# A change to a kernel

A Trainium2 kernel in raw Bass. Each change is traced through the code before it is run; then its result is given, and at the end why.

## The inputs

From the reference program:

~~~python
kernel_name = 'mk_lm_tower_d2_tok_ids768_r4_8aaa90'
~~~

The reference program's inputs, by name, type and shape:

~~~text
x: int32 [8, 512]
L0_tok_wte: float32 [50257, 192]
L0_tok_W_proj: float32 [512, 192]
L0_tok_ln_w: float32 [192]
L0_tok_ln_b: float32 [192]
L0_tok_W_val: float32 [512, 192]
L0_tok_W_out: float32 [192, 512]
L0_tok_trace0: float32 [8, 64, 64]
L0_attn_W_qkv: float32 [192, 576]
L0_attn_W_proj: float32 [192, 192]
L0_attn_b_proj: float32 [192]
L0_attn_proj_mat: float32 [44, 16]
L0_ffn_phi: float32 [192, 64, 1]
L0_ffn_scale: float32 [1]
L0_ffn_w1: float32 [64, 192, 768]
L0_ffn_b1: float32 [64, 768]
L0_ffn_w2: float32 [64, 768, 192]
L0_ffn_b2: float32 [64, 192]
L1_attn_w_qkv: float32 [192, 576]
L1_attn_b_qkv: float32 [576]
L1_attn_w_proj: float32 [192, 192]
L1_attn_b_proj: float32 [192]
L1_ffn_ln1_g: float32 [192]
L1_ffn_ln1_b: float32 [192]
L1_ffn_qkv_w: float32 [192, 576]
L1_ffn_qkv_b: float32 [576]
L1_ffn_proj_w: float32 [192, 192]
L1_ffn_proj_b: float32 [192]
L1_ffn_ln2_g: float32 [192]
L1_ffn_ln2_b: float32 [192]
L1_ffn_gate_w: float32 [192, 8]
L1_ffn_w1: float32 [8, 192, 768]
L1_ffn_b1: float32 [8, 768]
L1_ffn_w2: float32 [8, 768, 192]
L1_ffn_b2: float32 [8, 192]
~~~

## The kernel

This version passes the check below. Parts that the changes do not touch are left out, as marked.

~~~python
import concourse.bass as bass
from concourse import mybir
F32 = mybir.dt.float32
BF16 = mybir.dt.bfloat16
I32 = mybir.dt.int32
U32 = mybir.dt.uint32
ALU = mybir.AluOpType
ACT = mybir.ActivationFunctionType
AX = mybir.AxisListType
RED = bass.bass_isa.ReduceOp
P = 128
B, S, D = 8, 512, 192
T = S // P
NT = B * T
DC = 96
NC = D // DC
TH, TD = 8, 64
NH, HD = 12, 16
NG, HG = 3, 4
NF = 44
NE, HID = 64, 768
NX = 8
KH = HID // P
MAGIC = 12582912.0
EPS = 1e-5
IDENT = 8
TR = 2 * P
# ... lines 28 to 35 left out
RW = HEAD + D
SLOT = 4 * (2 * HID + KH * D)
GE, RING = 4, 3
EXPERT = HID + HH + KH * D
H_AT, X_AT, C_AT = 0, 24576, 49152
R_AT = C_AT + 6144
E_AT = R_AT + 8 * SLOT
END = 207872
# ... lines 44 to 65 left out
class Link:
    def __init__(self, eng, sem, base=0):
        self.eng, self.sem, self.base, self.n = eng, sem, base, 0
    def __call__(self, ins):
        self.n += 1
        ins.then_inc(self.sem, 1)
        self.eng.wait_ge(self.sem, self.base + self.n)
# ... lines 73 to 96 left out
class Signal:
    def __init__(self, nc, name, per=1, credit=0):
        self.sem, self.per, self.credit = SEMS.new(nc, name), per, credit
    def start(self, eng):
        if self.credit:
            eng.sem_inc(self.sem, self.credit)
    def wait(self, eng, b, k):
        eng.wait_ge(self.sem, b * self.per + (k + self.credit))
# ... lines 105 to 109 left out
    link(v.scalar_tensor_tensor(out=work, in0=dm, scalar=h / 2.0, in1=dm, op0=ALU.mult, op1=ALU.mult))
# ... lines 111 to 117 left out
    m.ps = nc.alloc_psum_tensor("ps", [P, 8, 512], F32).ap()
    c = Cut(m.arena, C_AT, R_AT)
    m.H = Cut(m.arena, H_AT, X_AT)(P, [B, T, D])
    m.X = Cut(m.arena, X_AT, C_AT)(P, [B, T, D])
    m.ident = c(P, [P])
    m.identb = c(P, [P], BF16)
    m.ST = c(P, [B, T, 6])
    m.mean = c(P, [B, T])
# ... lines 126 to 137 left out
def embed_and_trace(nc, m, io):
# ... lines 139 to 152 left out
    ps = m.ps
    sem = lambda name: SEMS.new(nc, name)
    s_idx, s_w, s_lw, s_const = sem("idx_loaded"), sem("tok_weights_loaded"), sem("tok_ln_loaded"), sem("constants_set")
    s_rows = [nc.alloc_semaphore(f"rows_gathered{b}") for b in range(B)]
    m.ident_set = s_const
# ... lines 158 to 163 left out
    s_lk, s_h, s_hc, s_l3, s_sk = (sem(n) for n in (
        "embed_chain", "h_product", "h_stored", "embed_chain3", "embed_stats_chain"))
    with nc.Block(no_gpsimd_drain=True) as block:
# ... lines 167 to 178 left out
        def _(pool):
            pool.memset(m.ident, 0.0).then_inc(s_const, 1)
# ... lines 181 to 190 left out
            pool.tensor_copy(m.identb, m.ident).then_inc(s_const, 1)
# ... lines 192 to 198 left out
        def _(v):
# ... lines 200 to 210 left out
            def rows(b):
# ... lines 212 to 221 left out
                v.tensor_tensor(QN[j], QN[j], lnb[:, None, :].to_broadcast([P, T, D]), ALU.add).then_inc(s_qn, 1)
# ... lines 223 to 254 left out
        def _(act):
# ... lines 256 to 261 left out
            def part(b):
# ... lines 263 to 265 left out
                act.activation(TS[j], ps[:, j, 0:2 * D].rearrange("p (u d) -> p u d", u=2),
                               ACT.Copy).then_inc(s_ts, 1)
                for c in range(NC):
                    act.wait_ge(s_qt, 2 * b + c + 1)
                    act.activation(QT[:, c, b, :, 1:P + 1], ps[0:DC, 2 + c, :].rearrange("p (t q) -> p t q", t=T),
                                   ACT.Copy).then_inc(s_qtc, 1)
# ... lines 272 to 344 left out
def layer_norm_constants(nc, m, name):
    s_chain, s_var, s_std = (SEMS.new(nc, f"{name}_{n}") for n in ("chain", "var", "std"))
    st = m.ST.rearrange("p b t s -> p (b t) s")
    flat = lambda a: a.rearrange("p b t -> p (b t)")
    dm, work, var, mean, rstd = flat(m.wk[0]), flat(m.wk[1]), flat(m.var), flat(m.mean), flat(m.rstd)
# ... lines 350 to 354 left out
    def scalar(act):
        act.wait_ge(s_var, 1)
        act.wait_ge(s_chain, 6)
        act.activation(work, var, ACT.Sqrt, bias=m.eps, scale=1.0 / D).then_inc(s_std, 1)
    return vector, scalar
def linear_attention(nc, m, io):
# ... lines 361 to 363 left out
    g2 = Cut(m.arena, R_AT, END)
# ... lines 365 to 374 left out
    XN = g1(P, [T, D])
    zrow, mask, little = g1(P, [2 * RW]), g1(2 * NF, [2, HD]), g1(P, [1])
    gmax, nstab = m.sc[:, 0:1], m.sc[:, 1:2]
    ps, xts = m.ps, io.la_xt
    sem = lambda name: SEMS.new(nc, name)
# ... lines 380 to 438 left out
        for at, w, bank, to in ((0, D + FH, 0, 0), (D + FH, FH, 1, D)):
# ... lines 440 to 450 left out
    xn, xt, xc, kp, kd = S1("rows_normed"), S1("rows_turned"), S1("rows_turned_copied"), \
        S1("k_products", T, T + 1), S1("k_features", T, 2)
    s_lk, s_mx, s_gm, s_ns = (sem(f"la_{n}") for n in ("k_chain", "row_max", "global_max", "guard_ready"))
    s_xs = [sem(f"la_turned_rows{j}_stored") for j in range(2)]
    with nc.Block(no_gpsimd_drain=True) as block:
        @block.vector
        def _(v):
            xn.start(v)
            kd.start(v)
            def norm(b):
                xt.wait(v, b, 0)
                for t in range(T):
                    ins = v.tensor_scalar(XN[:, t, :], m.H[:, bass.ds(b, 1), t, :].rearrange("p o d -> p (o d)"),
                                          m.mean[:, bass.ds(b, 1), t], m.rstd[:, bass.ds(b, 1), t],
                                          ALU.subtract, ALU.mult)
                ins.then_inc(xn.sem, 1)
# ... lines 467 to 483 left out
            v.tensor_reduce(gmax, MX, AX.XY, ALU.max).then_inc(s_mx, 1)
# ... lines 485 to 491 left out
        def _(act):
# ... lines 493 to 495 left out
            with act.Fori(0, B // 2) as i:
                for j in range(2):
# ... lines 498 to 501 left out
                    act.activation(XTs[j], ps[0:DC, 4:6, :], ACT.Copy).then_inc(xc.sem, 1)
        @block.sync
        def _(sp):
            with sp.Fori(0, B // 2) as i:
                for j in range(2):
                    b = 2 * i + j
                    xc.wait(sp, b, 1)
                    sp.dma_start(xts[bass.ds(b, 1)].rearrange("o p c s -> (o p) c s"), XTs[j]).then_inc(s_xs[j], 16)
# ... lines 510 to 512 left out
        def _(pe):
            xt.start(pe)
            kp.start(pe)
            def turn(b):
                xn.wait(pe, b, 1)
                xc.wait(pe, b, 0)
                for c in range(NC):
                    for t in range(T):
                        ins = pe.transpose(ps[0:DC, 4 + c, t * P:(t + 1) * P], XN[:, t, c * DC:(c + 1) * DC], m.ident)
                ins.then_inc(xt.sem, 1)
            def batch(b, j, ahead):
                xc.wait(pe, b, 1)
# ... lines 525 to 541 left out
    with nc.Block(no_gpsimd_drain=True) as block:
        @block.sync
        def _(sp):
            with sp.Fori(0, B // 2) as i:
                for j in range(2):
                    b = 2 * i + j
                    prev(sp, vp, i, j)
                    sp.dma_start(XTs[j], xts[bass.ds(b, 1)].rearrange("o p c s -> (o p) c s")).then_inc(xl[j], 16)
        @block.scalar
        def _(act):
            for s in (ke, kvs):
                s.start(act)
            def exp(b):
                keys = KD[:, bass.ds(b, 1), :, :].rearrange("p o t f -> p (o t f)")
                act.activation(keys, keys, ACT.Exp, bias=nstab).then_inc(ke.sem, 1)
            def store(b, j):
                kv.wait(act, b, 1)
                kvt.wait(act, b, 0)
                act.activation(KVs, ps[0:6 * HW, 2 + 2 * j:4 + 2 * j, 0:FH], ACT.Copy).then_inc(kvs.sem, 1)
# ... lines 561 to 605 left out
        def _(pe):
            for s in (vp, kv, kvt):
                s.start(pe)
            def turn(b):
                kvs.wait(pe, b, 1)
                kvb.wait(pe, b, 0)
                for a in range(6):
                    w = 6 * HW
                    ins = pe.transpose(ps[0:2 * NF, 6 + a // 3, a % 3 * w:(a % 3 + 1) * w],
                                       KVs[:, a // 3, a % 3 * 2 * NF:(a % 3 + 1) * 2 * NF], m.ident[0:w, 0:w])
                ins.then_inc(kvt.sem, 1)
# ... lines 617 to 652 left out
    with nc.Block(no_gpsimd_drain=True) as block:
        @block.sync
        def _(sp):
            with sp.Fori(0, B // 2) as i:
                for j in range(2):
                    b = 2 * i + j
                    prev(sp, qp, i, j)
                    sp.dma_start(XTs[j], xts[bass.ds(b, 1)].rearrange("o p c s -> (o p) c s")).then_inc(xq[j], 16)
                    prev(sp, num, i, j)
                    sp.dma_start(KX[j].rearrange("p w a k d -> p (w a k d)"),
                                 KVA[:, bass.ds(b, 1)].rearrange("p o w a k d -> p (o w a k d)")).then_inc(xk[j], 16)
        @block.vector
        def _(v):
# ... lines 666 to 668 left out
            def chain(b, link, t):
# ... lines 670 to 679 left out
                v.tensor_tensor(QD[j].rearrange("p (g h f) -> p g h f", g=2, h=6), features(t), by_head(dg[j]),
                                ALU.subtract).then_inc(qd.sem, 1)
            def normalise(b, half):
                rows = slice(0, P if half == 0 else D - P)
                num.wait(v, b, half + 1)
                v.reciprocal(RD[rows], ps[rows, 6, :]).then_inc(s_rd, 1)
# ... lines 686 to 717 left out
        def _(act):
            for s in (qe, qc):
                s.start(act)
            with act.Fori(0, B // 2) as i:
                for j in range(2):
                    b = 2 * i + j
                    prev(act, num, i, j)
                    for t in range(T + 1):
                        if t < T:
                            qd.wait(act, b, t + 1)
                            act.activation(QD[t % 2], QD[t % 2], ACT.Exp).then_inc(qe.sem, 1)
                        if t:
                            qt.wait(act, b, t)
                            act.activation(Q1T[j][:, :, (t - 1) * P:t * P].rearrange("p (g a) q -> p g a q", g=2),
                                           ps[0:2 * NF, 4:6, 0:3 * P].rearrange("p g (a q) -> p g a q", a=3),
                                           ACT.Identity, bias=little[0:2 * NF]).then_inc(qc.sem, 1)
        @block.tensor
        def _(pe):
            for s in (qp, qt, num, pr):
                s.start(pe)
            def turn(b, t):
                qe.wait(pe, b, t + 1)
                qc.wait(pe, b, t)
                for a in range(6):
                    ins = pe.transpose(ps[0:2 * NF, 4 + a // 3, a % 3 * P:(a % 3 + 1) * P],
                                       QD[t % 2][:, a * 2 * NF:(a + 1) * 2 * NF], m.ident)
                ins.then_inc(qt.sem, 1)
# ... lines 745 to 757 left out
            def project(b):
                ot.wait(pe, b, 2)
                for t in range(T):
                    to = ps[:, 6 + t // 2, t % 2 * D:(t % 2 + 1) * D]
                    pe.matmul(to, OT[:, 0, t * P:(t + 1) * P], Wp[:, 0, :], start=True, stop=False)
                    ins = pe.matmul(to, OT[0:D - P + 1, 1, t * P:(t + 1) * P], Wp[0:D - P + 1, 1, :],
                                    start=False, stop=True)
                ins.then_inc(pr.sem, 1)
            def batch(b, i, j, behind, last_behind):
                pe.wait_ge(xq[j], 16 * (i + 1))
                products(pe, b, j, 0, 0, qd, qp)
                if behind:
                    turn(b - 1, 3)
# ... lines 771 to 776 left out
                turn(b, 0)
                products(pe, b, j, 2, 0, qd, qp)
                turn(b, 1)
# ... lines 780 to 782 left out
                turn(b, 2)
            batch(0, 0, 0, False, False)
            batch(1, 0, 1, True, False)
            with pe.Fori(1, B // 2) as i:
                for j in range(2):
                    batch(2 * i + j, i, j, True, True)
            turn(B - 1, 3)
# ... lines 790 to 793 left out
            project(B - 1)
def ring_load(sp, m, io, B1, g, part):
    r = g % RING
    w = slice(0, HID + HH) if part == 0 else slice(HID + HH, EXPERT)
    for q in range(GE):
        sp.dma_start(m.EW[:, GE * r + q, w], io.sm_w[GE * g + q][:, w]).then_inc(m.ring[r], 16)
    if part == 0:
        sp.dma_start(B1[r], io.sm_b1[GE * g:GE * g + GE, :]).then_inc(m.ring[r], 16)
RING_LOAD = 16 * (2 * GE + 1)
def soft_moe(nc, m, io):
    g1 = Cut(m.arena, X_AT, C_AT)
    g2 = Cut(m.arena, R_AT + 4 * RING * GE * EXPERT, END)
# ... lines 806 to 812 stand in the diff
    ones, pick = g3(DC, [DC]), g3(GE, [GE, 32])
    XSs = [g3(P, [2, GE, 32]), g1(P, [2, GE, 32])]
# ... lines 815 to 824 stand in the diff
    ps = m.ps
    sem = lambda name: SEMS.new(nc, name)
    ln_v, ln_s = layer_norm_constants(nc, m, "sm_ln")
    s_w, s_sq, s_sum, s_nr, s_ch, s_n = (sem(f"sm_{n}") for n in (
        "weights_loaded", "phi_squared", "phi_summed", "phi_norm", "prep_chain", "row_norms"))
    with nc.Block(no_gpsimd_drain=True) as block:
        @block.sync
        def _(sp):
            sp.dma_start(phi, io.sm_phi.rearrange("(c p) n o -> p c (n o)", c=NC)).then_inc(s_w, 16)
            sp.dma_start(scale, io.sm_scale.partition_broadcast(DC)).then_inc(s_w, 16)
            sp.dma_start(b2, io.sm_b2).then_inc(s_w, 16)
        @block.vector
        def _(v):
            ln_v(v)
            l = Link(v, s_ch)
# ... lines 840 to 843 left out
            v.tensor_tensor(phisq, phi, phi, ALU.mult).then_inc(s_sq, 1)
# ... lines 845 to 847 left out
            l(v.reciprocal(nrm, nrm))
            l(v.tensor_tensor(r2, m.rstd, nrm, ALU.mult))
            v.wait_ge(s_nr, 1)
            l(v.tensor_scalar(phisq[:, 0, :], phisq[:, 0, :], 1e-12, None, ALU.max))
            l(v.reciprocal(phisq[:, 0, :], phisq[:, 0, :]))
            l(v.tensor_scalar(phisq[:, 0, :], phisq[:, 0, :], scale, None, ALU.mult))
            for c in range(NC):
                ins = v.tensor_tensor(phi[:, c, :], phi[:, c, :], phisq[:, 0, :], ALU.mult)
            l(ins)
        @block.scalar
        def _(act):
# ... lines 859 to 861 left out
            act.activation(phisq[:, 0, :], ps[0:DC, 0, 0:NE], ACT.Sqrt).then_inc(s_nr, 1)
        @block.tensor
        def _(pe):
            pe.wait_ge(s_sq, 1)
            pe.wait_ge(s_ch, 1)
            for c in range(NC):
                ins = pe.matmul(ps[0:DC, 0, 0:NE], ones, phisq[:, c, :], start=(c == 0), stop=(c == NC - 1))
            ins.then_inc(s_sum, 1)
    S1 = lambda n: Signal(nc, f"sm_{n}", 1, 2)
    xb, xt, xc, lg, lc, ln, dt, dn, dnc, cx, cc, ct, ctc, xs, xsc = (S1(n) for n in (
        "rows_normed", "rows_turned", "rows_turned_copied", "logits_turned", "logits_copied", "logits",
        "dispatch", "dispatch_turned", "dispatch_copied", "combine_shifted", "combine",
# ... lines 874 to 998 stand in the diff
                for part in range(2):
                    ring_load(sp, m, io, B1, g, part)
        @block.gpsimd
        def _(pool):
            pool.memset(pick, 0.0).then_inc(s_pick, 1)
            pool.wait_ge(s_pick, 1)
            pool.affine_select(out=pick, in_=pick, compare_op=ALU.not_equal, fill=1.0, base=0,
                               pattern=[[-1, GE], [0, 32]], channel_multiplier=1).then_inc(s_pick, 1)
            pool.wait_ge(s_pick, 2)
    NGR = NE // GE
    st, hp, gl, tp, tc, yp, yc = (Signal(nc, f"sm_{n}", 1, 2) for n in (
        "slots_staged", "hidden", "gelu", "hidden_turned", "hidden_turned_copied", "expert_out", "out_copied"))
# ... lines 1011 to 1014 left out
    with nc.Block(no_gpsimd_drain=True) as block:
        @block.vector
        def _(v):
            st.start(v)
            tc.start(v)
            for g in range(NGR):
                j = g % 2
                hp.wait(v, g, -1)
                v.tensor_copy(XSs[j][:, :, :, 0:B], XS[:, :, GE * g:GE * g + GE, :]).then_inc(st.sem, 1)
                tp.wait(v, g, 1)
                yp.wait(v, g, -1)
                v.tensor_copy(HT[j].rearrange("p (a k) q -> p a (k q)", a=2),
                              ps[:, 4:6, 0:3 * P]).then_inc(tc.sem, 1)
        @block.scalar
        def _(act):
            gl.start(act)
            yc.start(act)
            for g in range(NGR):
# ... lines 1033 to 1035 left out
                act.activation(HG[j].rearrange("p (a h) -> p a h", a=2),
# ... lines 1037 to 1039 left out
                act.activation(YS[j], ps[:, 6 + j, 0:D], ACT.Copy).then_inc(yc.sem, 1)
        @block.tensor
        def _(pe):
# ... lines 1043 to 1045 left out
            for g in range(NGR):
# ... lines 1047 to 1056 left out
                for q in range(GE):
                    for half in range(2):
                        rows = slice(64 * half, 64 * half + 64)
                        ins = pe.matmul(ps[32 * q:32 * q + 32, 2 * j + half, 0:HH], XSs[j][rows, 1, q, :],
                                        m.EW[rows, slot + q, HID:HID + HH], start=False, stop=True)
# ... lines 1062 to 1064 left out
                for k in range(KH):
                    ins = pe.transpose(ps[:, 4 + k // 3, k % 3 * P:(k % 3 + 1) * P],
                                       HG[j].rearrange("p (q k) -> p k q", k=KH)[:, k, :], m.ident)
# ... lines 1068 to 1070 left out
                for k in range(KH):
                    for q in range(GE):
                        at = HID + HH + k * D
                        ins = pe.matmul(ps[32 * q:32 * q + 32, 6 + j, 0:D], HT[j][:, k, 32 * q:32 * q + 32],
                                        m.EW[:, slot + q, at:at + D], start=(k == 0), stop=(k == KH - 1))
# ... lines 1076 to 1081 left out
                yp.wait(sp, g - RING, 1)
                ring_load(sp, m, io, B1, g, 1)
        @block.gpsimd
        def _(pool):
            ysf.start(pool)
            for g in range(NGR):
                j = g % 2
                yc.wait(pool, g, 1)
                for q in range(GE):
                    pool.dma_start(ydram[GE * g + q], YS[j][32 * q:32 * q + B, :]).then_inc(s_y[j], 16)
                pool.wait_ge(s_y[j], 16 * GE * (g // 2 + 1))
                pool.sem_inc(ysf.sem, 1)
            pool.dma_start(YB, ydram).then_inc(s_ty, 16)
# ... lines 1095 to 1101 stand in the diff
            hh.start(v)
            v.tensor_tensor(YB, YB, b2[:, None, :].to_broadcast([NE, B, D]), ALU.add).then_inc(s_b, 1)
            with v.Fori(0, B // 2) as i:
                for j in range(2):
                    b = 2 * i + j
                    yo.wait(v, b, 1)
                    v.tensor_tensor(m.H[:, b, :, :], ps[:, 4 * j:4 * j + T, 0:D], m.H[:, b, :, :],
                                    ALU.add).then_inc(hh.sem, 1)
                    hh.wait(v, b, 1)
                    for t in range(T):
                        v.bn_stats(m.ST[:, b, t, :], m.H[:, b, t, :])
        @block.scalar
        def _(act):
            cst.start(act)
            with act.Fori(0, B // 2) as i:
                for j in range(2):
                    b = 2 * i + j
                    yo.wait(act, b, -1)
                    act.activation(CS[j], CT[:, b, :], ACT.Copy).then_inc(cst.sem, 1)
        @block.tensor
        def _(pe):
            yo.start(pe)
            pe.wait_ge(s_b, 1)
            with pe.Fori(0, B // 2) as i:
                for j in range(2):
# ... lines 1127 to 1129 left out
                    for t in range(T):
                        ins = pe.matmul(ps[:, 4 * j + t, 0:D], CS[j][:, t * P:(t + 1) * P], YB[:, b, :],
                                        start=True, stop=True)
                    ins.then_inc(yo.sem, 1)
def quantised_attention(nc, m, io):
    g2 = Cut(m.arena, R_AT, END)
    QF, KF = g2(P, [B, NG, S]), g2(P, [B, NG, S])
    VF = g2(P, [B, T, D])
# ... lines 1138 to 1142 left out
    WPb, bp, OQ = g2(P, [NG, D], BF16), g2(P, [D]), g2(P, [NG, S], BF16)
    TMP = g2(P, [NG * S])
    after = g2.at
    XQ, XQT = g2(P, [T, D], BF16), [g2(DC, [NC, S], BF16) for _ in range(2)]
    Wf, WQ, WV = g2(DC, [NC, 3 * D]), g2(DC, [NC, 2 * NH, 32], BF16), g2(DC, [NC, D], BF16)
    WPf, BQ, bv = TMP[:, 0:NG * D].rearrange("p (g d) -> p g d", g=NG), g2(P, [2 * NG]), g2(P, [D])
# ... lines 1149 to 1154 left out
    ps = m.ps
    sem = lambda name: SEMS.new(nc, name)
# ... lines 1157 to 1160 left out
    def quant_scale(link, v, am, scl, inv):
        link(v.tensor_scalar(scl, am, 1.0 / 127.0, 1e-8, ALU.mult, ALU.max))
        link(v.reciprocal(inv, scl))
    with nc.Block(no_gpsimd_drain=True) as block:
# ... lines 1165 to 1187 left out
        def _(v):
            ln_v(v)
            with v.Fori(0, B) as b:
                for t in range(T):
                    v.tensor_scalar(m.X[:, b, t, :], m.H[:, b, t, :], m.mean[:, b, t:t + 1],
                                    m.rstd[:, b, t:t + 1], ALU.subtract, ALU.mult).then_inc(s_x, 1)
# ... lines 1194 to 1197 left out
            v.wait_ge(s_w, 16 * (3 + 2 * HG))
# ... lines 1199 to 1217 left out
    tm, xq, xt, xc, qk, ev, vp, vd = S1("x_scaled"), S1("x_rounded"), S1("x_turned"), S1("x_turned_copied"), \
        S1("q_k_products"), S1("q_k_stored", 2), S1("v_products", 2, 3), S1("v_stored", 2)
    s_lk, s_mx, s_mr = sem("qa_qkv_chain"), sem("qa_qkv_maxima"), sem("qa_qkv_maxima_of_all")
    batch_of = lambda ap, b: ap[:, bass.ds(b, 1)]
    with nc.Block(no_gpsimd_drain=True) as block:
        @block.scalar
        def _(act):
            for s in (tm, xc, ev):
                s.start(act)
            def scale(b):
                xq.wait(act, b, 0)
                act.activation(TMP[:, 0:T * D], batch_of(m.X, b).rearrange("p o t d -> p (o t d)"), ACT.Identity,
                               bias=magic, scale=inv[:, 0:1]).then_inc(tm.sem, 1)
            def turned(b, j):
                xt.wait(act, b, 1)
                vp.wait(act, b, -2)
                act.activation(XQT[j], ps[0:DC, 0, :].bitcast(BF16).rearrange("p (c s) -> p c s", c=NC),
                               ACT.Copy).then_inc(xc.sem, 1)
            def store(b, k):
                qk.wait(act, b, 1)
                for g in range(NG):
                    s = NG * k + g
                    ins = act.activation(batch_of((QF, KF)[k], b)[:, :, g, :].rearrange("p o s -> p (o s)"),
                                         ps[:, 1 + s, :], ACT.Identity, bias=BQ[:, s:s + 1], scale=s_qkv)
                ins.then_inc(ev.sem, 1)
# ... lines 1243 to 1257 left out
        def _(v):
            xq.start(v)
            vd.start(v)
            def round_x(b):
                tm.wait(v, b, 1)
                xt.wait(v, b, 0)
                v.tensor_scalar(XQ, TMP[:, 0:T * D].rearrange("p (t d) -> p t d", t=T), MAGIC, None,
                                ALU.subtract).then_inc(xq.sem, 1)
            def batch(b, ahead):
# ... lines 1267 to 1281 left out
                v.tensor_reduce(batch_of(AM, b)[:, :, 1], batch_of(KF, b), AX.XYZ, ALU.max,
                                apply_absolute_value=True).then_inc(s_lk, 1)
# ... lines 1284 to 1287 left out
            v.wait_ge(s_lk, B)
            v.tensor_reduce(am2, AM.rearrange("p b s -> p s b"), AX.X, ALU.max).then_inc(s_mx, 1)
# ... lines 1290 to 1301 left out
        def _(pe):
            for s in (xt, qk, vp):
                s.start(pe)
            def turn(b):
                xq.wait(pe, b, 1)
                xc.wait(pe, b, 0)
                tb = ps[0:DC, 0, :].bitcast(BF16)
                for c in range(NC):
                    for t in range(T):
                        at = c * S + t * P
                        ins = pe.transpose(tb[:, at:at + P], XQ[:, t, c * DC:(c + 1) * DC], m.identb)
                ins.then_inc(xt.sem, 1)
# ... lines 1314 to 1321 left out
            def batch(b, j, ahead):
                xc.wait(pe, b, 1)
# ... lines 1324 to 1346 left out
    with nc.Block(no_gpsimd_drain=True) as block:
# ... lines 1348 to 1359 left out
        def _(v):
            rq.start(v)
            v.memset(ones, 1.0).then_inc(s_on, 1)
            with v.Fori(0, B // 2) as i:
                for j in range(2):
                    b = 2 * i + j
                    for k, dst in enumerate((QI, KI)):
                        tq.wait(v, b, k + 1)
                        v.tensor_scalar(dst[:, bass.ds(b, 1), :, :].rearrange("p o g s -> p (o g s)"),
                                        TM[(j + k) % 2], MAGIC, None, ALU.subtract).then_inc(rq.sem, 1)
# ... lines 1370 to 1373 left out
                    v.tensor_scalar(VIb[:, :, 0:HD], rounded, MAGIC, None, ALU.subtract).then_inc(rq.sem, 1)
# ... lines 1375 to 1379 left out
        def _(sp):
            sp.wait_ge(s_on, 1)
            rq.wait(sp, B - 1, 3)
            for j in range(HG):
                rows = slice(32 * j + HD, 32 * j + HD + 3)
                sp.dma_start(KI[rows].rearrange("p b g s -> p b (g s)"),
                             ones[0:3, None, :].to_broadcast([3, B, NG * S])).then_inc(s_one, 16)
# ... lines 1387 to 1394 left out
    sp1, nbs, ex = Signal(nc, "qa_scores", N1, N1 + 1), Signal(nc, "qa_row_max", N1, 4), \
        Signal(nc, "qa_row_sum", N1, 4)
    s_lk = sem("qa_pass1_chain")
    with nc.Block(no_gpsimd_drain=True) as block:
        @block.sync
        def _(sp):
# ... lines 1401 to 1403 left out
            with sp.Fori(0, B // 2) as i:
                for j in range(2):
# ... lines 1406 to 1412 left out
                    sp.dma_start(io.routed_in[bass.ds(b * region, region)].rearrange("(n p h) d -> p n (h d)", p=P, h=2),
                                 pad_rows[:, None, :].to_broadcast([P, PART, 2 * RW])).then_inc(m.padded, 16)
        @block.tensor
        def _(pe):
            sp1.start(pe)
            pe.wait_ge(s_one, 16 * HG)
            with pe.Fori(0, B // 2) as i:
                for j in range(2):
                    b = 2 * i + j
                    sg[j].wait(pe, i, 16 * HG)
                    for n in range(N1):
                        h, u = n // 2, n % 2
                        ex.wait(pe, b, n - 3)
# ... lines 1426 to 1430 left out
        def _(v):
            with v.Fori(0, B) as b:
                for n in range(N1):
                    h, u = n // 2, n % 2
                    sp1.wait(v, b, n + 1)
                    v.tensor_reduce(MXq[:, b, 2 * u:2 * u + 2, at_head(h)], ps[:, 2 * (n % 4):2 * (n % 4) + 2, :], AX.X,
                                    ALU.max).then_inc(s_lk, 1)
        @block.gpsimd
        def _(pool):
            nbs.start(pool)
            for b in range(B):
                for n in range(N1):
                    pool.wait_ge(s_lk, b * N1 + (n + 1))
                    ex.wait(pool, b, n - 3)
# ... lines 1445 to 1447 left out
        def _(act):
# ... lines 1449 to 1451 left out
            for b in range(B):
                for n in range(N1):
# ... lines 1454 to 1459 left out
                    ins.then_inc(ex.sem, 1)
# ... lines 1461 to 1473 left out
    with nc.Block(no_gpsimd_drain=True) as block:
        @block.vector
        def _(v):
            l = Link(v, s_a)
            l(v.tensor_reduce(pmax, RS, AX.XYZ, ALU.min))
            v.reciprocal(pmax, pmax).then_inc(s_b, 1)
# ... lines 1480 to 1498 left out
        def _(act):
# ... lines 1500 to 1502 left out
            act.activation(BT[:, 4:8, :].rearrange("p (u b) s -> p u (b s)", u=2),
                           ps[0:3 * NH, 2:4, :].bitcast(BF16), ACT.Copy).then_inc(s_bc, 1)
# ... lines 1505 to 1529 left out
    NU = 2 * NH
# ... lines 1531 to 1533 left out
    with nc.Block(no_gpsimd_drain=True) as block:
# ... lines 1535 to 1541 left out
        def _(pe):
            st.start(pe)
            av.start(pe)
            pe.wait_ge(s_q, 16 * NG * HG)
# ... lines 1546 to 1556 left out
            def batch(b, i, j, ahead):
                for n in range(NU):
# ... lines 1559 to 1561 left out
                    elif ahead:
                        if n + 2 == NU:
                            pe.wait_ge(km[1 - j], 16 * (HG + 1) * (i + j + 1))
# ... lines 1565 to 1572 left out
            pe.wait_ge(km[0], 16 * (HG + 1))
# ... lines 1574 to 1581 left out
        def _(act):
# ... lines 1583 to 1585 left out
            for b in range(B):
                for n in range(NU):
                    st.wait(act, b, n + 1)
                    rd.wait(act, b, n - 1)
                    act.activation(PF[n % 2], ps[:, 2 * (n % 3):2 * (n % 3) + 2, :].rearrange("p a s -> p (a s)"),
                                   ACT.Exp, scale=c_reg).then_inc(pe_.sem, 1)
        @block.vector
        def _(v):
            rd.start(v)
            of.start(v)
            def out(b, j, g):
                OFb = OF[:, bass.ds(b, 1), g, :].rearrange("p o s -> p (o s)")
                av.wait(v, b, 2 * HG * (g + 1))
# ... lines 1599 to 1614 left out
    to, oq, pr, hh = Signal(nc, "qa_out_scaled", 1, 1), Signal(nc, "qa_out_rounded", 1, 1), \
        Signal(nc, "qa_projected", 1, 2), Signal(nc, "qa_stream_updated", 1, 2)
    OQs = [OQ, VS[1].rearrange("p t h d -> p (t h d)").rearrange("p (g s) -> p g s", g=NG)]
    with nc.Block(no_gpsimd_drain=True) as block:
# ... lines 1619 to 1623 left out
        def _(v):
# ... lines 1625 to 1628 left out
            v.tensor_reduce(am3, OM, AX.XY, ALU.max).then_inc(s_f, 1)
# ... lines 1630 to 1632 left out
            def round_out(b, j):
                to.wait(v, b, 1)
                pr.wait(v, b, -1)
                v.tensor_scalar(OQs[j], TMP.rearrange("p (g s) -> p g s", g=NG), MAGIC, None,
                                ALU.subtract).then_inc(oq.sem, 1)
            def add(b, j):
# ... lines 1639 to 1643 left out
                v.tensor_tensor(Hb, Hb, bp[:, None, :].to_broadcast([P, T, D]), ALU.add).then_inc(s_e, 1)
# ... lines 1645 to 1656 left out
        def _(act):
            to.start(act)
            act.wait_ge(s_e, 3)
            with act.Fori(0, B) as b:
                oq.wait(act, b, 0)
                act.activation(TMP, OF[:, b, :, :].rearrange("p g s -> p (g s)"), ACT.Identity, bias=magic,
                               scale=inv3).then_inc(to.sem, 1)
# ... lines 1664 to 1676 left out
def prev(eng, signal, i, j):
    n = signal.per
    eng.wait_ge(signal.sem, n * (2 * i + j) + (signal.credit - n))
# ... lines 1680 to 1683 left out
def routed_attention(nc, m, io):
    g2 = Cut(m.arena, R_AT, END)
    ST_ = [[g2(KR + 3, [NH, S], BF16) for _ in range(2)] for _ in range(2)]
    gx = Cut(m.arena, X_AT, C_AT)
    X, XA, XT2 = [gx(P, [T, D]) for _ in range(2)], [gx(P, [T, RW]) for _ in range(2)], gx(DC, [NC, S])
# ... lines 1689 to 1691 left out
    MB, before, allb = gx(P, [T + 1, NX], BF16), gx(P, [P], BF16), gx(P, [P], BF16)
# ... lines 1693 to 1695 left out
    CI, NTE, EA, EB = gx(P, [NX], I32), gx(P, [NX]), gx(P, [NX]), gx(P, [NX])
# ... lines 1697 to 1706 left out
    XN, XT = g2(P, [T, D]), g2(DC + 1, [NC, S])
# ... lines 1708 to 1714 left out
    ps, ra = m.ps, m.wk[1]
    parts = io.ra_parts
    sem = lambda name: SEMS.new(nc, name)
# ... lines 1718 to 1720 left out
    with nc.Block(no_gpsimd_drain=True) as block:
        @block.sync
        def _(sp):
# ... lines 1724 to 1735 left out
            for j in range(HG):
                sp.dma_start(Wp[32 * j:32 * j + HD], io.ra_Wproj.rearrange(
                    "(g j d) n -> j d g n", g=NG, j=HG)[j]).then_inc(s_w, 16)
# ... lines 1739 to 1742 left out
        def _(v):
# ... lines 1744 to 1752 left out
            v.wait_ge(s_w, 16 * (5 + HG))
            v.memset(XT[DC:DC + 1, 0, :], 1.0)
        @block.scalar
        def _(act):
            ln_s(act)
            act.wait_ge(s_v4, 1)
            act.activation(m.wk[2], m.wk[2], ACT.Sqrt, bias=m.eps).then_inc(s_s4, 1)
    S1 = lambda n, per=1, credit=1: Signal(nc, f"ra_{n}", per, credit)
    NU = 2 * NH
    xn, xt, xc, qp, qc, vd = S1("rows_normed"), S1("rows_turned"), S1("rows_turned_copied"), \
        S1("qkv_products", 5), S1("q_k_copied", 4), S1("v_stored")
    rest, p1, p2 = S1("part0_off", 2), S1("part1_rounded", 2), S1("part2_stored", 2)
    u1, mx = S1("scores", NU, NU + 1), S1("row_max", NU, 2)
# ... lines 1766 to 1770 left out
    s_c, s_bt, s_bc = (sem(f"ra_shift_{n}") for n in ("parts", "turned", "copied"))
    def split_maxima(pool, b):
        rows = slice(b * T, (b + 1) * T)
        for k in range(3):
            pool.tensor_copy(BP[:, rows, k, :], M[:, rows, :]).then_inc(s_c, 1)
            pool.wait_ge(s_c, 5 * b + 2 * k + 1)
            if k < 2:
                pool.tensor_tensor(M[:, rows, :], M[:, rows, :], BP[:, rows, k, :], ALU.subtract).then_inc(s_c, 1)
# ... lines 1779 to 1788 left out
    def load_stacks(eng, b, j, done, sides=(0, 1)):
        one = slice(b, b + 1) if isinstance(b, int) else bass.ds(b, 1)
        for k in sides:
            for n, pair in enumerate(PAIRS):
                src = parts[one].rearrange("o k n f (j d) s -> (o k) n d (f j) s", d=HD)[k, pair[k]]
                eng.dma_start(ST_[j][k][HD * n:HD * n + HD, :, :], src).then_inc(done, 16)
    with nc.Block(no_gpsimd_drain=True) as block:
        @block.vector
        def _(v):
            for s in (xn, mx):
                s.start(v)
            def norm(b):
                xt.wait(v, b, 0)
                for t in range(T):
                    ins = v.tensor_scalar(XN[:, t, :], m.H[:, bass.ds(b, 1), t, :].rearrange("p o d -> p (o d)"),
                                          m.mean[:, bass.ds(b, 1), t], ra[:, bass.ds(b, 1), t],
                                          ALU.subtract, ALU.mult)
                ins.then_inc(xn.sem, 1)
            def maxima(b, units):
                for n in units:
                    u1.wait(v, b, n + 1)
                    v.tensor_reduce(MX[:, bass.ds(b, 1), 2 * (n % 2):2 * (n % 2) + 2, n // 2].rearrange(
                        "p o t -> p (o t)"), ps[:, 2 * (n % 2):2 * (n % 2) + 2, :], AX.X, ALU.max, negate=True
                                    ).then_inc(mx.sem, 1)
# ... lines 1813 to 1910 left out
        def _(pe):
            for s in (xt, qp, u1):
                s.start(pe)
            def turn(b, c):
                if c == 0:
                    xn.wait(pe, b, 1)
                    qc.wait(pe, b, 0)
                for t in range(T):
                    ins = pe.transpose(ps[0:DC, 4 + c, t * P:(t + 1) * P], XN[:, t, c * DC:(c + 1) * DC], m.ident)
                if c == NC - 1:
                    ins.then_inc(xt.sem, 1)
# ... lines 1922 to 1974 left out
    NS = NG * T
    st, ex, av = S1("scores_turned", 2 * NS, 2 * NS + 1), S1("exp", 2 * NS, 3), S1("read_out", NS, NS + 1)
# ... lines 1977 to 1979 left out
    SG = lambda n, per=1: Signal(nc, f"ra_gate_{n}", per, 0)
    gv, gr, xa, gt, gc, lp, lc, mk, rk, po = SG("var"), SG("rstd"), SG("rows_normed"), SG("rows_turned", 2), \
        SG("rows_turned_copied", 2), SG("logits"), SG("logits_copied"), SG("masks"), SG("ranks"), SG("places")
    s_gl, s_gb, s_ir, s_d, s_e, s_te = (sem(f"ra_gate_{n}") for n in (
        "chain", "rows_scaled", "return_rows_set", "gap", "gap_exp", "tile_tables"))
# ... lines 1985 to 1991 left out
    with nc.Block(no_gpsimd_drain=True) as block:
# ... lines 1993 to 2012 left out
        def _(pe):
# ... lines 2014 to 2039 left out
            def logits(p, bank):
                gc.wait(pe, p, 2)
                for t in range(T):
                    for c in range(NC):
                        ins = pe.matmul(ps[:, bank, t * NX:(t + 1) * NX], XT2[:, c, t * P:(t + 1) * P], gw[:, c, :],
                                        start=(c == 0), stop=(c == NC - 1))
                ins.then_inc(lp.sem, 1)
# ... lines 2047 to 2137 left out
        def _(v):
# ... lines 2139 to 2142 left out
            chain, gate = Link(v, s_l3), Link(v, s_gl)
# ... lines 2144 to 2161 left out
            def norm(p):
                gr.wait(v, p, 1)
                if p > 1:
                    v.wait_ge(s_sc[1], 16 * T * (p - 1))
                for t in range(T):
                    ins = v.tensor_scalar(XA[p % 2][:, t, HEAD:RW], X[p % 2][:, t, :], mean2[:, t:t + 1],
                                          rstd2[:, t:t + 1], ALU.subtract, ALU.mult)
                ins.then_inc(xa.sem, 1)
            def logits(p, bank):
                v.tensor_tensor(m.H[:, p, :, :], m.H[:, p, :, :], X[p % 2], ALU.add)
                lp.wait(v, p, 1)
                v.tensor_scalar(LG, ps[:, bank, 0:T * NX].rearrange("p (t n) -> p t n", t=T), 1.0, None, ALU.mult
                                ).then_inc(lc.sem, 1)
# ... lines 2175 to 2236 left out
            x, y, step = NTE, EA, 1
            while step < NX:
                v.tensor_copy(y[:, 0:step], x[:, 0:step])
                gate(v.tensor_tensor(y[:, step:NX], x[:, step:NX], x[:, 0:NX - step], ALU.add))
                x, y, step = y, (EB if y is EA else EA), 2 * step
# ... lines 2242 to 2306 left out
def routed_experts(nc, m, io):
    ps, GT, WR, wl = m.ps, m.GT, m.WR, m.wl
    xd, yd = io.routed_in, io.routed_out
    sem = lambda name: SEMS.new(nc, name)
    w = m.after_rows
    two = lambda shape: [w(P, shape) for _ in range(2)]
    XM, XT, HT, YM = m.XM, two([2, TR]), two([KH, TR]), two([2, D])
# ... lines 2314 to 2317 left out
    xt, xc, hp, gl, yp, yc, yf = S2("rows_turned"), S2("rows_turned_copied"), S2("hidden", 3), S2("gelu", 3), \
# ... lines 2319 to 2514 left out
~~~

## The check

Each version is built for the chip and then run in the instruction-level simulator with its race detector on. The run must end, and the outputs must be finite and agree with the reference within bounds. A version can fail by a data race, a semaphore race, a deadlock, NaN or inf, wrong values, a read of memory that it has not written, or a refusal by the build. The simulator fills memory that was never written with NaN and refuses most reads of bytes that still belong to an earlier tile. The race detector takes semaphore waits and drains, with what follows from them, as order. Queue order serves between TensorE's matmuls and transposes, except in the row-tile case below; on another engine it does not order a compute instruction's write after an earlier compute instruction's read, whatever the distance. It also counts as data races, when nothing orders them, two engines on one PSUM bank and 32-partition quadrant, reads included; two matmuls from different row tiles of one tiling mode into one bank and quadrant; and two Pool instructions in which different Q7 cores both read or both write the same 16 partitions, the cores being counted from each operand's start partition. A wait on an engine's compute instruction covers its earlier compute instructions. Most reads of SBUF or PSUM bytes last written under another tensor's name are refused, padding included.

## Change 1, to the kernel above

~~~diff
--- before.py
+++ after.py
@@ -806,7 +806,7 @@
     CT = g1(NE, [B, S])
     YB, b2 = g1(NE, [B, D]), g1(NE, [D])
     two = lambda parts, shape: [g2(parts, shape) for _ in range(2)]
-    XB, XT = two(P, [T, D]), two(DC, [NC, S])
+    XB, XT = [g2(P, [T, D]) for _ in range(4)], g2(DC, [NC, S])
     XS = g2(P, [2, NE, B])
     g3 = Cut(m.arena, m.small.at, R_AT)
     phi, phisq = g3(DC, [NC, NE]), g3(DC, [NC, NE])
@@ -815,10 +815,12 @@
     B1 = [g2(GE, [HID]) for _ in range(RING)]
     mt, rt, cm, cs = two(NE, [1]), two(NE, [1]), two(P, [T]), two(P, [T])
     shared = g2.at
-    LT, DT = two(NE, [S]), two(NE, [S])
-    CN, DN = two(P, [T, NE]), two(P, [T, NE])
+    LT, DT = g2(NE, [S]), g2(NE, [S])
+    CN, DN = two(P, [T, NE]), g2(P, [T, NE])
     g2.at = shared
-    HG, HT = two(P, [HID]), two(P, [KH, P])
+    HG = two(P, [HID])
+    flat = [x.rearrange("p t d -> p (t d)") for x in XB]
+    HT = [x.rearrange("p (k q) -> p k q", k=KH) for x in flat[0:2]]
     YS = two(P, [D])
     scale = m.sc[0:DC, 2:3]
     r2, nrm = m.wk[1], m.wk[2]
@@ -874,125 +876,129 @@
         "combine_turned", "combine_stored", "slots", "slots_stored"))
     s_pick = sem("sm_bias_rows_picked")
     mx, ex, ce, s_lk = S1("slot_max"), S1("dispatch_exp"), S1("combine_exp"), sem("sm_chain")
-    def side_by_side(eng, steps, chain=None, links=0):
-        with eng.Fori(0, B // 2) as i:
-            link = Link(eng, chain, i * links) if links else None
-            for step in steps:
-                for j in range(2):
-                    step(2 * i + j, j, link) if links else step(2 * i + j, j)
-            assert not links or link.n == links
+    TURNED, LOGITS, LOGITS_T, DISPATCH_T, SLOTS, COMBINE_T = 0, 2, 3, 4, 5, 6
+    def skewed(steps):
+        for i in range(-1, B + 1):
+            for step, lag in steps:
+                if 0 <= i + lag < B:
+                    step(i + lag)
     with nc.Block(no_gpsimd_drain=True) as block:
         @block.vector
         def _(v):
             for s in (xb, mx, dt, dnc, cx, cc, xsc):
                 s.start(v)
-            def norm(b, j, link):
-                xs.wait(v, b, -1)
-                for t in range(T):
-                    ins = v.tensor_scalar(XB[j][:, t, :], m.H[:, bass.ds(b, 1), t, :].rearrange("p o d -> p (o d)"),
-                                          m.mean[:, bass.ds(b, 1), t], r2[:, bass.ds(b, 1), t],
+            link = Link(v, s_lk)
+            def norm(b):
+                if b > 3:
+                    xs.wait(v, b, -3)
+                for t in range(T):
+                    ins = v.tensor_scalar(XB[b % 4][:, t, :], m.H[:, b, t, :], m.mean[:, b, t:t + 1], r2[:, b, t:t + 1],
                                           ALU.subtract, ALU.mult)
                 ins.then_inc(xb.sem, 1)
-            def slot_max(b, j, link):
+            def slot_max(b):
                 lg.wait(v, b, 1)
-                link(v.tensor_reduce(mt[j], ps[0:NE, 4 * j + 2, :], AX.X, ALU.max))
-                v.tensor_scalar(mt[j], mt[j], -1.0, None, ALU.mult).then_inc(mx.sem, 1)
-            def dispatch(b, j, link):
+                ex.wait(v, b, -1)
+                link(v.tensor_reduce(mt[b % 2], ps[0:NE, LOGITS, :], AX.X, ALU.max))
+                v.tensor_scalar(mt[b % 2], mt[b % 2], -1.0, None, ALU.mult).then_inc(mx.sem, 1)
+            def dispatch(b):
                 ex.wait(v, b, 1)
-                link(v.reciprocal(rt[j], rt[j]))
-                v.tensor_scalar(DT[j], DT[j], rt[j], None, ALU.mult).then_inc(dt.sem, 1)
-            def combine_shift(b, j, link):
+                link(v.reciprocal(rt[b % 2], rt[b % 2]))
+                v.tensor_scalar(DT, DT, rt[b % 2], None, ALU.mult).then_inc(dt.sem, 1)
+            def combine_shift(b):
                 ln.wait(v, b, 1)
-                lp = ps[:, 4 * j + 3, 0:T * NE].rearrange("p (t n) -> p t n", t=T)
-                link(v.tensor_reduce(cm[j], lp, AX.X, ALU.max))
+                lp = ps[:, LOGITS_T, 0:T * NE].rearrange("p (t n) -> p t n", t=T)
+                link(v.tensor_reduce(cm[b % 2], lp, AX.X, ALU.max))
                 ct.wait(v, b, -1)
-                v.tensor_tensor(CN[j], lp, cm[j][:, :, None].to_broadcast([P, T, NE]), ALU.subtract
+                v.tensor_tensor(CN[b % 2], lp, cm[b % 2][:, :, None].to_broadcast([P, T, NE]), ALU.subtract
                                 ).then_inc(cx.sem, 1)
-            def dispatch_copy(b, j, link):
+            def dispatch_copy(b):
                 dn.wait(v, b, 1)
-                v.tensor_copy(DN[j], ps[:, 4 * j, 0:T * NE].rearrange("p (t n) -> p t n", t=T)).then_inc(dnc.sem, 1)
-            def combine(b, j, link):
+                xs.wait(v, b, 0)
+                v.tensor_copy(DN, ps[:, DISPATCH_T, 0:T * NE].rearrange("p (t n) -> p t n", t=T)).then_inc(dnc.sem, 1)
+            def combine(b):
                 ce.wait(v, b, 1)
-                link(v.tensor_reduce(cs[j], CN[j], AX.X, ALU.add))
-                link(v.reciprocal(cs[j], cs[j]))
-                v.tensor_tensor(CN[j], CN[j], cs[j][:, :, None].to_broadcast([P, T, NE]), ALU.mult
+                link(v.tensor_reduce(cs[b % 2], CN[b % 2], AX.X, ALU.add))
+                link(v.reciprocal(cs[b % 2], cs[b % 2]))
+                v.tensor_tensor(CN[b % 2], CN[b % 2], cs[b % 2][:, :, None].to_broadcast([P, T, NE]), ALU.mult
                                 ).then_inc(cc.sem, 1)
-            def store_slots(b, j, link):
+            def store_slots(b):
                 xs.wait(v, b, 1)
-                v.tensor_copy(XS[:, :, :, b], ps[:, 4 * j + 2, 0:2 * NE].rearrange("p (c n) -> p c n", c=2)
+                v.tensor_copy(XS[:, :, :, b], ps[:, SLOTS, 0:2 * NE].rearrange("p (c n) -> p c n", c=2)
                               ).then_inc(xsc.sem, 1)
-            side_by_side(v, (norm, slot_max, dispatch, combine_shift, dispatch_copy, combine, store_slots),
-                         s_lk, 10)
+            norm(0)
+            skewed(((dispatch, 0), (combine_shift, 0), (norm, 2), (store_slots, -1), (dispatch_copy, 0), (combine, 0),
+                    (slot_max, 1)))
         @block.scalar
         def _(act):
             for s in (xc, lc, ex, ce, ctc):
                 s.start(act)
-            def turned(b, j):
+            def turned(b):
                 xt.wait(act, b, 1)
-                act.activation(XT[j], ps[0:DC, 4 * j:4 * j + 2, :], ACT.Copy).then_inc(xc.sem, 1)
-            def logits(b, j):
+                lg.wait(act, b, 0)
+                act.activation(XT, ps[0:DC, TURNED:TURNED + NC, :], ACT.Copy).then_inc(xc.sem, 1)
+            def logits(b):
+                lg.wait(act, b, 1)
+                ln.wait(act, b, 0)
+                act.activation(LT, ps[0:NE, LOGITS, :], ACT.Copy).then_inc(lc.sem, 1)
                 mx.wait(act, b, 1)
-                ln.wait(act, b, -1)
-                act.activation(LT[j], ps[0:NE, 4 * j + 2, :], ACT.Copy).then_inc(lc.sem, 1)
-                dn.wait(act, b, -1)
-                act.activation(DT[j], ps[0:NE, 4 * j + 2, :], ACT.Exp, bias=mt[j], accum_out=rt[j]).then_inc(ex.sem, 1)
-            def combine(b, j):
+                dn.wait(act, b, 0)
+                act.activation(DT, ps[0:NE, LOGITS, :], ACT.Exp, bias=mt[b % 2], accum_out=rt[b % 2]).then_inc(ex.sem, 1)
+            def combine(b):
                 cx.wait(act, b, 1)
-                act.activation(CN[j], CN[j], ACT.Exp).then_inc(ce.sem, 1)
-            def store(b, j):
+                act.activation(CN[b % 2], CN[b % 2], ACT.Exp).then_inc(ce.sem, 1)
+            def store(b):
                 ct.wait(act, b, 1)
-                act.activation(CT[:, b, :], ps[0:NE, 4 * j + 1, :], ACT.Copy).then_inc(ctc.sem, 1)
-            side_by_side(act, (turned, logits, combine, store))
+                act.activation(CT[:, b, :], ps[0:NE, COMBINE_T, :], ACT.Copy).then_inc(ctc.sem, 1)
+            skewed(((logits, 0), (turned, 1), (combine, 0), (store, -1)))
         @block.tensor
         def _(pe):
             for s in (xt, lg, ln, dn, ct, xs):
                 s.start(pe)
-            def turn(b, j):
+            pe.wait_ge(m.ident_set, IDENT)
+            def turn(b):
                 xb.wait(pe, b, 1)
-                dnc.wait(pe, b, -1)
-                ctc.wait(pe, b, -1)
+                xc.wait(pe, b, 0)
                 for c in range(NC):
                     for t in range(T):
-                        ins = pe.transpose(ps[0:DC, 4 * j + c, t * P:(t + 1) * P], XB[j][:, t, c * DC:(c + 1) * DC],
+                        ins = pe.transpose(ps[0:DC, TURNED + c, t * P:(t + 1) * P], XB[b % 4][:, t, c * DC:(c + 1) * DC],
                                            m.ident)
                 ins.then_inc(xt.sem, 1)
-            def logits(b, j):
+            def logits(b):
                 xc.wait(pe, b, 1)
-                xsc.wait(pe, b, -1)
+                ex.wait(pe, b, 0)
                 for c in range(NC):
-                    ins = pe.matmul(ps[0:NE, 4 * j + 2, :], phi[:, c, :], XT[j][:, c, :],
-                                    start=(c == 0), stop=(c == NC - 1))
+                    ins = pe.matmul(ps[0:NE, LOGITS, :], phi[:, c, :], XT[:, c, :], start=(c == 0), stop=(c == NC - 1))
                 ins.then_inc(lg.sem, 1)
-            def turn_logits(b, j):
-                pe.wait_ge(m.ident_set, IDENT)
+            def turn_logits(b):
                 lc.wait(pe, b, 1)
-                cx.wait(pe, b, -1)
-                for t in range(T):
-                    ins = pe.transpose(ps[:, 4 * j + 3, t * NE:(t + 1) * NE], LT[j][:, t * P:(t + 1) * P],
+                cx.wait(pe, b, 0)
+                for t in range(T):
+                    ins = pe.transpose(ps[:, LOGITS_T, t * NE:(t + 1) * NE], LT[:, t * P:(t + 1) * P],
                                        m.ident[0:NE, 0:NE])
                 ins.then_inc(ln.sem, 1)
-            def turn_dispatch(b, j):
-                pe.wait_ge(m.ident_set, IDENT)
+            def turn_dispatch(b):
                 dt.wait(pe, b, 1)
-                for t in range(T):
-                    ins = pe.transpose(ps[:, 4 * j, t * NE:(t + 1) * NE], DT[j][:, t * P:(t + 1) * P],
+                dnc.wait(pe, b, 0)
+                for t in range(T):
+                    ins = pe.transpose(ps[:, DISPATCH_T, t * NE:(t + 1) * NE], DT[:, t * P:(t + 1) * P],
                                        m.ident[0:NE, 0:NE])
                 ins.then_inc(dn.sem, 1)
-            def turn_combine(b, j):
-                pe.wait_ge(m.ident_set, IDENT)
+            def turn_combine(b):
                 cc.wait(pe, b, 1)
-                for t in range(T):
-                    ins = pe.transpose(ps[0:NE, 4 * j + 1, t * P:(t + 1) * P], CN[j][:, t, :], m.ident)
+                ctc.wait(pe, b, 0)
+                for t in range(T):
+                    ins = pe.transpose(ps[0:NE, COMBINE_T, t * P:(t + 1) * P], CN[b % 2][:, t, :], m.ident)
                 ins.then_inc(ct.sem, 1)
-            def slots(b, j):
+            def slots(b):
                 dnc.wait(pe, b, 1)
+                xsc.wait(pe, b, 0)
                 for c, to, columns in ((0, slice(0, P), slice(0, P)), (1, slice(0, 64), slice(P, D)),
                                        (1, slice(64, P), slice(P, D))):
                     for t in range(T):
-                        ins = pe.matmul(ps[to, 4 * j + 2, c * NE:(c + 1) * NE], XB[j][:, t, columns],
-                                        DN[j][:, t, :], start=(t == 0), stop=(t == T - 1))
+                        ins = pe.matmul(ps[to, SLOTS, c * NE:(c + 1) * NE], XB[b % 4][:, t, columns],
+                                        DN[:, t, :], start=(t == 0), stop=(t == T - 1))
                 ins.then_inc(xs.sem, 1)
-            side_by_side(pe, (turn, logits, turn_logits, turn_dispatch, slots, turn_combine))
+            skewed(((turn, 1), (turn_logits, 0), (slots, -1), (turn_dispatch, 0), (logits, 1), (turn_combine, -1)))
         @block.sync
         def _(sp):
             for g in range(RING):
@@ -1095,7 +1101,7 @@
             pool.wait_ge(s_ty, 16)
     s_b, cst, yo, hh = sem("sm_b2_added"), Signal(nc, "sm_combine_staged", 1, 2), \
         Signal(nc, "sm_mixed", 1, 2), Signal(nc, "sm_stream_updated", 1, 2)
-    CS = [x[0:NE, 0, :] for x in XT]
+    CS = [x[0:NE, 0:S] for x in flat[2:4]]
     with nc.Block(no_gpsimd_drain=True) as block:
         @block.vector
         def _(v):
~~~

### Trace

1. The hunks in order.
- Hunk 1: `XB` goes from two to four tiles `[P, T, D]`; `XT` becomes one tile.
- Hunk 2: `LT`, `DT`, `DN` become single; `CN` stays double; `HT` becomes a view of `XB[0:2]`; `HG`, `YS` still start at `shared`.
- Hunk 3: `side_by_side` loops are replaced by an unrolled `skewed`; fixed banks TURNED 0-1, LOGITS 2, LOGITS_T 3, DISPATCH_T 4, SLOTS 5, COMBINE_T 6; the waits of all three engines are rewritten.
- Hunk 4: `CS` becomes a view of `XB[2:4]`, rows `0:NE`, columns `0:S`.

2. Signal arithmetic. `S1` has per 1, credit 2, and `wait` asks for `b + k + 2`. With n increments the semaphore reads n + 2, so the wait needs n ≥ b + k. k = 1 means batch b done, k = 0 batch b−1 done, k = −1 batch b−2, k = −3 batch b−4.

3. Issue orders, i from −1 to 8.
- Vector: norm0; i=−1: norm1, slot_max0; i=0: dispatch0, combine_shift0, norm2, dispatch_copy0, combine0, slot_max1; i=1: dispatch1, combine_shift1, norm3, store_slots0, dispatch_copy1, combine1, slot_max2; i=8: store_slots7.
- Scalar: i=−1: turned0; i=0: logits0, turned1, combine0; i=1: logits1, turned2, combine1, store0; i=8: store7.
- Tensor: i=−1: turn0, logits0; i=0: turn1, turn_logits0, turn_dispatch0, logits1; i=1: turn2, turn_logits1, slots0, turn_dispatch1, logits2, turn_combine0; i=8: slots7, turn_combine7.

4. Bank 2, LOGITS. Three readers: Vector `v.tensor_reduce(mt[b % 2], ps[0:NE, LOGITS, :], AX.X, ALU.max)`, the Scalar Copy into `LT`, and the Scalar Exp into `DT`. The old `logits` on Scalar began with `mx.wait(act, b, 1)`, so both Scalar reads followed the Vector reduce. The new text:
`lg.wait(act, b, 1)`
`ln.wait(act, b, 0)`
`act.activation(LT, ps[0:NE, LOGITS, :], ACT.Copy).then_inc(lc.sem, 1)`
`mx.wait(act, b, 1)`
The wait on `mx` now stands after the Copy.

5. Is the Copy still ordered with the reduce for b = 0? PE logits0 raises `lg` from 2 to 3. Vector slot_max0 waits `lg` ≥ 3 and `ex.wait(v, 0, -1)`, `ex` ≥ 1, met by the credit. Scalar logits0 waits `lg` ≥ 3 and `ln` ≥ 2, met by the credit. Scalar's earlier work is turned0, whose waits lead back to Vector norm0 only, which precedes the reduce. Vector's earlier work, norm0 and norm1, waits on nothing (`if b > 3`). Neither instruction waits on the other. Both read bank 2, partitions 0 to 63 (NE = 64), all 512 columns: quadrants 0 and 1. The check counts two engines on one bank and quadrant as a race, reads included. The Trainium skill, page "PSUM — Partial Sum Buffer", states that a ScalarE read with a VectorE read of one bank and quadrant raises the collision error and returns wrong data to colliding readers. This is a data race on the first batch.

6. Later batches repeat it. For b = 4, `ln` ≥ 6 means turn_logits3, which waited `cx` for batch 2; on Vector that is combine_shift2 at i=2, earlier than slot_max4 at i=3. Scalar's preceding combine3 waits `cx` for batch 3, combine_shift3, also issued before slot_max4. The reduce waits `ex` for batch 2, long before the Copy of batch 4. Batch 7 has the same shape. No chain joins the pair in any batch.

7. Does anything fail before that pair? norm0 reads `m.H`, `m.mean`, `r2` with integer `b`, written in earlier blocks. turn0 waits `ident_set` ≥ 8, `xb` ≥ 3 and `xc` ≥ 2; turned0 waits `xt` ≥ 3 and `lg` ≥ 2; logits0 waits `xc` ≥ 3 and `ex` ≥ 2. Each is met by one increment or the credit, so the run reaches step 5's pair cleanly.

8. Writer of bank 2. `ex.wait(pe, b, 0)` holds PE logits b until Exp b−1; that wait covers the earlier Copy, and Exp b−1 followed `mx`, which covers the reduce. Overwrite of the bank is closed.

9. Deadlock, trip 0 to 1. PE i=0: turn1 needs norm1 and turned0; turn_logits0 needs `lc` from the Copy; turn_dispatch0 needs dispatch0, which needs Exp0, which needs slot_max0; logits1 needs turned1 and Exp0. turned1 needs turn1 and `lg` for batch 0. Vector i=0 ends with slot_max1 waiting for PE logits1, available. Trip 1: slots0 needs dispatch_copy0; store_slots0 needs slots0; dispatch_copy1 needs turn_dispatch1 and slots0. Trip 2: norm4 waits `xs` n ≥ 1, slots0, issued at PE i=1. turn_combine1 at PE i=2 needs store0 at Scalar i=1, which needs turn_combine0 at PE i=1. Trip 8 needs only results from trip 7. Every wait points to earlier work; no cycle.

10. Other buffers.
- Banks 0-1: `xc.wait(pe, b, 0)` holds turn b behind turned b−1.
- `XT`: `lg.wait(act, b, 0)` holds the overwrite behind matmul b−1.
- `LT`: `ln.wait(act, b, 0)`. `DT`: `dn.wait(act, b, 0)` covers turn_dispatch b−1 and, through `dt`, Vector's scaling.
- Bank 3: `cx.wait(pe, b, 0)`; bank 4: `dnc.wait(pe, b, 0)`; bank 5: `xsc.wait(pe, b, 0)`; bank 6: `ctc.wait(pe, b, 0)`. Each has one reading engine.
- `DN`: `xs.wait(v, b, 0)`. `XB[b % 4]`: slots b−4 done, which on the PE queue also follows turn b−4.
- `CN[b % 2]`: `ct.wait(v, b, -1)`; `mt[b % 2]`: `ex.wait(v, b, -1)`.
- `rt[b % 2]`: Exp b waits `mx` for b, and slot_max b follows dispatch b−2 on Vector, covered by that wait.
- `Link(v, s_lk)` counts from base 0 in unrolled code, consistent.
All of these hold.

11. Space and views. Bytes per partition: `XB` +6144, `XT` −4096. The shared region was the larger of 4096+4096+2048+2048 = 12288 and `HG` 6144 + `HT` 6144 + `YS` 1536 = 13824; it is now the larger of 2048+2048+2048+1024 = 7168 and 7680. Net change 2048 − 6144 = −4096, so less of the arena is used. `flat` rows hold T·D = 768 = KH·128 elements, fitting `HT`; `CS` takes 512 of 768. Both are views of one arena, written in their later blocks by the copies `tc` and `cst` before PE reads them. The waits of the `HT` and `CS` readers are among the lines left out; the diff does not touch them.

12. Weighing. The build should accept the change: shapes fit, space falls, operands are SBUF or PSUM as before. No deadlock appears. The one fault is the unordered pair of steps 4 to 6, the Vector reduce and the Scalar Copy on bank 2, quadrants 0 and 1, with no semaphore path between them on any schedule, first in batch 0. The forecast is a data race reported by the detector as a PSUM bank conflict.

Verdict before the run: it fails with a data race (chance of passing: 4 in 100).

### Result

The version failed with a data race.

~~~text
PsumBankConflict: PSUM bank conflict (core 0): DVE READ(ps) and the earlier Activation READ(ps) both use PSUM bank 2, partitions 0-31, and nothing orders them: the earlier instruction is Activation instruction #126 and engine DVE is only synchronized with Activation instructions through #125.
Prior Instruction I-3295 : ACT Activation wait:S[sm_logits]>=2 out=[dt.float32@arena_set+48960:[[51968, 64], [1, 512]]] in=[dt.float32@ps_set+1024:[[4096, 64], [1, 512]], 0, 1, 0] func=ActivationFunctionType.Copy  update:S[sm_logits_copied]++1
Current Instruction I-3057 : DVE TensorReduce wait:S[sm_dispatch_exp]>=1 out=[dt.float32@arena_set+48896:[[51968, 64], [1, 1]]] in=[dt.float32@ps_set+1024:[[4096, 64], [1, 512]]] op=AluOpType.max axis=AxisListType.X  update:S[sm_chain]++1
Prior Instruction Traceback:
  File
~~~

## Trying a fix

Steps 4 to 6 already found this. The message's prior Activation Copy (I-3295, #126, waiting `sm_logits` >= 2) and current DVE TensorReduce (I-3057) both read bank 2, partitions 0-31 in the conflict; DVE is synchronized through #125 only. `logits` needs the `mx` wait before its Copy.

~~~diff
--- before.py
+++ after.py
@@ -938,8 +938,7 @@
                 act.activation(XT, ps[0:DC, TURNED:TURNED + NC, :], ACT.Copy).then_inc(xc.sem, 1)
             def logits(b):
-                lg.wait(act, b, 1)
+                mx.wait(act, b, 1)
                 ln.wait(act, b, 0)
                 act.activation(LT, ps[0:NE, LOGITS, :], ACT.Copy).then_inc(lc.sem, 1)
-                mx.wait(act, b, 1)
                 dn.wait(act, b, 0)
                 act.activation(DT, ps[0:NE, LOGITS, :], ACT.Exp, bias=mt[b % 2], accum_out=rt[b % 2]).then_inc(ex.sem, 1)
~~~

`mx` for batch b is raised after the reduce, which itself waited for `lg`, so both Scalar reads follow the matmuls and the Vector read. `slot_max` of batch b is issued one trip before Scalar `logits` of b, so no cycle is added, and no count or space changes. `ex` holds the next reduce behind both Scalar reads through the next matmul. The remaining risk is a second fault in the left-out lines or in the reused views. Chance of passing: 93 in 100.

The patched version passed the check.

The run confirms that `mx.wait(act, b, 1)` before the Copy closes the conflict, and the check found no second fault; the patched version was not run on a chip. The patch cures the fault. The dropped `lg.wait(act, b, 1)` is covered, since `mx` is raised only after `slot_max` has waited for `lg`. The Copy no longer overlaps the reduce, and it also waits for the negation of `mt` that raises `mx`; the skewed order, fixed banks and views stay.

## Why change 1 failed

The deciding rule is in the check and in the Trainium skill, page "PSUM — Partial Sum Buffer": two engines must not access one bank and quadrant unordered, even if both only read. Before the change, `mx.wait(act, b, 1)` opened Scalar's `logits` and kept both of its reads behind Vector's reduce.

A chip would be harmed where the two reads overlap (not run): that page reports the collision error and wrong data for colliding readers.

The trace in hindsight. Steps 4 and 5 decided it: they named the moved `mx.wait`, the pair, bank 2 and batch 0.

Step 9 is false in "Trip 8 needs only results from trip 7": `store_slots` of batch 7 waits for `slots` of batch 7, and `store` of batch 7 waits for `turn_combine` of batch 7, both issued on PE at i = 8. No cycle follows from this. Step 7 is false in "Each is met by one increment or the credit" for `ident_set` ≥ 8: that semaphore has no credit and needs a count of 8, which likely comes from single increments in the embedding stage, partly in left-out lines. The run still reached the pair.

Step 11 rested on left-out lines for the waits before PE reads `HT` and `CS`, and for the element size in `Cut`; its sums recount correctly. The patched version passed with those views in place, which settles these doubts in the simulator. Step 6's repeat in later batches was not shown by a run of its own.

To carry over. When a rewrite moves a wait past an instruction that reads PSUM, list every engine that reads or writes that bank in the same 32-partition quadrant, and find what orders each pair of accesses from two different engines. Two readers on different engines are not ordered with each other merely because the same producer increment released both.
